# A change to a kernel

A Trainium2 kernel in Tile. Each change is traced through the code before it is run; then its result is given, and at the end why.

## The inputs

From the reference program:

~~~python
kernel_name = 'mk_seq_postln_d1_jaxref_r8_218c4b'
~~~

The reference program's inputs, by name, type and shape:

~~~text
L0_attn_x: float32 [16, 256, 128]
L0_attn_ln0_w: float32 [128]
L0_attn_ln0_b: float32 [128]
L0_attn_ln1_w: float32 [128]
L0_attn_ln1_b: float32 [128]
L0_attn_ln2_w: float32 [128]
L0_attn_ln2_b: float32 [128]
L0_attn_time_decay: float32 [128]
L0_attn_time_first: float32 [128]
L0_attn_tmk: float32 [128]
L0_attn_tmv: float32 [128]
L0_attn_tmr: float32 [128]
L0_attn_Wk: float32 [128, 128]
L0_attn_Wv: float32 [128, 128]
L0_attn_Wr: float32 [128, 128]
L0_attn_Wo: float32 [128, 128]
L0_attn_cmk: float32 [128]
L0_attn_cmr: float32 [128]
L0_attn_Wfk: float32 [512, 128]
L0_attn_Wfr: float32 [128, 128]
L0_attn_Wfv: float32 [128, 512]
L0_ffn_Ws1: float32 [128, 512]
L0_ffn_bs1: float32 [512]
L0_ffn_Ws2: float32 [256, 128]
L0_ffn_bs2: float32 [128]
L0_ffn_We1: float32 [12, 128, 768]
L0_ffn_be1: float32 [12, 768]
L0_ffn_We2: float32 [12, 384, 128]
L0_ffn_be2: float32 [12, 128]
L0_ffn_Wr: float32 [128, 12]
L0_ffn_br: float32 [12]
~~~

## The kernel

This version passes the check below. Parts that the changes do not touch are left out, as marked.

~~~python
from contextlib import ExitStack
import concourse.bass as bass
import concourse.tile as tile
from concourse import mybir
from concourse._compat import with_exitstack
from concourse.masks import make_identity
FP = mybir.dt.float32
I32 = mybir.dt.int32
U32 = mybir.dt.uint32
AF = mybir.ActivationFunctionType
ALU = mybir.AluOpType
ET = mybir.EngineType
AX = mybir.AxisListType
B, T, C = 16, 256, 128
N = B * T
GT = 512
G = N // GT
NS = GT // 128
NB = GT // T
NSUB = N // 128
H = 4 * C
NH = H // 128
NE = 12
HS = 2 * C
HR = 3 * C
JR = HR // 128
JS = HS // 128
TAU = 1.5
EPS = 1e-5
COLS = ["ln1_w", "ln1_b", "ln2_w", "ln2_b", "time_decay", "time_first", "tmk", "tmv", "tmr", "cmk", "cmr"]
NCOL = len(COLS)
OFF_BS1 = NCOL
NCOLS = OFF_BS1 + 2 * JS
NROW = 2 * C + NE
W = 132
RPE = N + 128
NBLK = 2 * N // 128 + NE - 1
NDUMP = NBLK - 2 * N // 128
W1 = 2 * HR + 2 * JR
WB = 32
LATE = (5, 6, 7)
FULL = {g: -(-max(0, 2 * GT * (g + 1) - 127 * NE) // 128) for g in (2, 4, 6)}
FULL[G - 1] = NBLK
SLOTS = {"wide": 31, "bank": 8, "s": 20, "m": 26, "pay": 2, "xb": 14, "b3": 8, "w1": 7}
DEPTH = 5
class Value:
    def __init__(self, kind, spare=0):
        self.spare = spare
        self.kind, self.tile, self.writers, self.readers, self.uses = kind, None, [], [], 0
    def __getitem__(self, key):
        return self.tile[key]
class Job:
    pass
class Plan:
    SEM, TABLE, RATE = 0.15, 1.28, 0.21
    def __init__(self, slots):
        self.free = {k: [(0.0, i, t) for i, t in enumerate(ts)] for k, ts in slots.items()}
        self.jobs = []
    def new(self, kind, spare=0):
        return Value(kind, spare)
    def job(self, engine, us, run, reads=(), writes=(), rank=0, table=None, kb=0, lag=0.0, after=()):
        j = Job()
        j.engine, j.us, j.run, j.rank, j.table, j.kb, j.lag = engine, us, run, rank, table, kb, lag
        j.values = list(dict.fromkeys([*reads, *writes]))
        deps = list(after)
        for v in reads:
            deps += v.writers
        for v in writes:
            deps += v.readers
        j.deps = list(dict.fromkeys(deps))
        for v in reads:
            v.readers.append(j)
        for v in writes:
            if v in reads:
                v.readers, v.writers = [], [j]
            else:
                v.writers.append(j)
        for v in j.values:
            v.uses += 1
        j.number = len(self.jobs)
        self.jobs.append(j)
        return j
    def emit(self, switch, emitted):
# ... lines 84 to 93 left out
        table, dma, done = None, 0.0, 0
        while done < len(self.jobs):
# ... lines 96 to 129 left out
            if j.kb:
                dma = max(dma, end + 1.2) + j.kb / 1000 / self.RATE
                end = max(dma + 0.5, end + j.lag)
            j.start, j.end = start, end
            for v in j.values:
                v.uses -= 1
                if v.uses == 0 and v.kind in self.free:
                    self.free[v.kind].append((end + self.SEM, v.slot, v.tile))
                    v.tile = None
            for o in heirs.get(j, ()):
                left[o] -= 1
                if left[o] == 0:
                    t = max(d.end + (0.0 if d.engine == o.engine and not d.kb else self.SEM) for d in o.deps)
                    ready[o.engine].append((t, o))
            done += 1
class Held(Value):
    def __init__(self, t):
        super().__init__(None)
        self.tile = self if t is None else t
@with_exitstack
def rwkv_moe_kernel(
    ctx: ExitStack,
    tc: tile.TileContext,
    x: bass.AP,
    cols: bass.AP,
    rows: bass.AP,
    wsq: bass.AP,
    wfk: bass.AP,
    wfv: bass.AP,
    wr: bass.AP,
    ws1: bass.AP,
    ws2: bass.AP,
    we1: bass.AP,
    we2: bass.AP,
    b2: bass.AP,
    out: bass.AP,
):
    nc = tc.nc
    PE, ACT, DVE, POOL, SP = "PE", "ACT", "DVE", "POOL", "SP"
    const = ctx.enter_context(tc.tile_pool(name="const", bufs=1))
    psum = ctx.enter_context(tc.tile_pool(name="psum", bufs=1, space=bass.MemoryType.PSUM))
    dram = ctx.enter_context(tc.tile_pool(name="dram", bufs=1, space=bass.MemoryType.DRAM))
    rows_x = dram.tile([NE * RPE + NDUMP * 128, W], FP, tag="rows_x", name="rows_x")
    res = dram.tile([2 * N + (NE + NDUMP) * 128, C], FP, tag="res", name="res")
    shapes = {
        "wide": [128, NB * (T + 1)], "bank": [128, GT], "s": [128, 16], "m": [128, 128],
        "pay": [128, NS, 2, W], "xb": [128, W], "b3": [128, JR, 128], "w1": [128, W1],
    }
    P = Plan({
        k: [(psum if k == "bank" else const).tile(shapes[k], FP, tag=f"{k}{i}", name=f"{k}_{i}") for i in range(n)]
        for k, n in SLOTS.items()
    })
    new, job = P.new, P.job
    def flat(t):
        return t[:, 0:GT]
    def seq(t):
        return t[:, 0:GT].rearrange("p (b t) -> p b t", t=T)
    def seq1(t):
        return t[:, 0 : NB * (T + 1)].rearrange("p (b t) -> p b t", t=T + 1)
    def was(t):
        return seq1(t)[:, :, 0:T]
    def now(t):
        return seq1(t)[:, :, 1:]
    def sub(t):
        return t[:, 0:GT].rearrange("p (s c) -> p s c", c=128)
    def xview(a, g):
        return a[g * GT : (g + 1) * GT, :].rearrange("(s p) c -> p s c", p=128)
    def held(shape, name, dtype=FP):
        return const.tile(shape, dtype, tag=name, name=name)
    X = [new("wide") for _ in range(G)]
    def load_x(g):
        job(SP, 0.35, lambda: nc.sync.dma_start(out=sub(X[g]), in_=xview(x, g)), (), (X[g],), rank=-90 + 20 * g, kb=256)
    rows_sb = held([128, NROW], "rows_sb")
    cols_sb = held([128, NCOLS], "cols_sb")
    wsq_sb = held([128, 5, C], "wsq_sb")
    wfk_sb = held([128, H], "wfk_sb")
    wfv_sb = held([128, NH, C], "wfv_sb")
    wr_sb = held([128, NE], "wr_sb")
    b2_sb = held([128, NS, C], "b2_sb")
    ws1_sb = held([128, 2 * HS], "ws1_sb")
    ws2_sb = held([128, JS, C], "ws2_sb")
    we2_sb = held([128, NE, JR, C], "we2_sb")
    rows_v, cols_v, wsq_v, wo_v = Held(rows_sb), Held(cols_sb), Held(wsq_sb), Held(wsq_sb)
    job(ACT, 0.45, lambda: nc.scalar.dma_start(out=cols_sb, in_=cols), (), (cols_v,), -99, kb=8)
    job(
        ACT, 0.45, lambda: nc.scalar.dma_start(out=rows_sb, in_=rows.partition_broadcast(128)), (), (rows_v,), -98, kb=134
    )
    def load(dst, src, value, rank, kb):
        job(SP, 0.35, lambda: nc.sync.dma_start(out=dst, in_=src), (), (value,), rank, kb=kb)
    wfk_v, wfv_v, wr_v, ws1_v, ws2_v, we2_v = (Held(t) for t in (wfk_sb, wfv_sb, wr_sb, ws1_sb, ws2_sb, we2_sb))
    load(wsq_sb, wsq, wsq_v, -60, 320)
    load(wfk_sb, wfk, wfk_v, 12, 256)
    load(wfv_sb, wfv, wfv_v, 13, 256)
    load(wr_sb, wr, wr_v, 25, 6)
    load(ws1_sb, ws1, ws1_v, 26, 256)
    load(ws2_sb, ws2, ws2_v, 27, 128)
    load(we2_sb, we2, we2_v, 80, 2304)
    def col(name):
        i = COLS.index(name)
        return cols_sb[:, i : i + 1]
    ident = held([128, 128], "ident")
    power = held([128, NS], "power")
    nc.gpsimd.memset(power, -0.5)
    make_identity(nc, ident)
    def ramp(name, p, pattern, base, by_partition):
        n = 1
        for _, k in pattern:
            n *= k
        i = held([p, n], name + "_i", I32)
        f = held([p, n], name)
        def run():
            nc.gpsimd.iota(i, pattern=pattern, base=base, channel_multiplier=by_partition)
            nc.gpsimd.tensor_copy(f, i)
        v = Held(f)
        job(POOL, 0.5, run, (), (v,), 20)
        return f, v
    iota_f, iota_v = ramp("iota_e", 128, [[1, NE]], 0, 0)
    epart, epart_v = ramp("epart", 128, [[RPE // 128, NE]], 0, 0)
    iota_b, iota_b_v = ramp("iota_b", 1, [[1, NBLK]], 0, 0)
    dest = held([128, NSUB, 2], "dest", I32)
    dest_v = Held(dest)
    job(
        POOL, 0.3, lambda: nc.gpsimd.iota(dest, pattern=[[128, NSUB], [N, 2]], base=0, channel_multiplier=1),
        (), (dest_v,), 21,
    )
    before, ones = held([128, 128], "before"), held([128, 128], "ones")
    counting = Held(before)
    def triangle():
        nc.gpsimd.memset(before, 1.0)
        nc.gpsimd.affine_select(
            out=before, in_=before, compare_op=ALU.is_gt, fill=0.0, base=0, pattern=[[1, 128]], channel_multiplier=-1
        )
        nc.gpsimd.memset(ones, 1.0)
    job(POOL, 0.7, triangle, (), (counting,), 22)
    gw = held([128, G, NS, WB], "gw")
    gw_v = [Held(gw) for _ in range(G)]
    def gate_columns():
        nc.gpsimd.memset(gw, 0.0)
        nc.gpsimd.memset(gw[:, :, :, NE : NE + 1], 1.0)
    job(POOL, 1.1, gate_columns, (), gw_v, 24)
    b2_v = Held(b2_sb)
    job(POOL, 0.5, lambda: nc.gpsimd.memset(b2_sb, 0.0), (), (b2_v,), 23)
    for s in range(NS):
        job(
            SP, 0.35, lambda s=s: nc.sync.dma_start(out=b2_sb[s * WB : s * WB + NE + 1, s, :], in_=b2),
            (b2_v,), (b2_v,), 28, kb=7,
        )
    fill = held([128, NE + NDUMP, W], "fill")
    fill_v = Held(fill)
    def zero_rows():
        nc.gpsimd.memset(fill, 0.0)
        nc.gpsimd.iota(
            fill.bitcast(I32)[:, :, C + 1], pattern=[[128, NE + NDUMP]], base=2 * N, channel_multiplier=1
        )
    def left_over():
        i = nc.sync.dma_start(
            out=rows_x[NE * RPE :, :].rearrange("(b p) w -> p b w", p=128), in_=fill[:, NE:, :]
        )
        apart(i, "rows_x", "rows of no expert")
    def apart(inst, group, reason):
        tc.declare_no_dep(inst.ins, group=group, reason=reason)
        tc.add_to_no_dep_group(group, inst.ins)
    in_rows = [Held(rows_x) for _ in range(G)]
    in_res = Held(res)
    wdec = held([128, 1], "wdec")
    half_u, half_w = held([128, 1], "half_u"), held([128, 1], "half_w")
    wdec_v = Held(wdec)
    def decay():
        nc.vector.tensor_scalar(half_u, col("time_first"), -0.5, None, ALU.mult)
        nc.vector.tensor_scalar(half_w, wdec, -0.5, None, ALU.mult)
        nc.vector.tensor_scalar(wdec, wdec, -1.0, None, ALU.mult)
    job(ACT, 0.2, lambda: nc.scalar.activation(wdec, col("time_decay"), AF.Exp), (cols_v,), (wdec_v,), -97, "E")
    job(DVE, 0.45, decay, (wdec_v,), (wdec_v,), 5)
    job(DVE, 0.25, lambda: nc.vector.tensor_scalar(wsq_sb[:, 3, :], wsq_sb[:, 3, :], 0.5, None, ALU.mult), (wsq_v,), (wo_v,), 17)
    job(DVE, 0.4, lambda: nc.vector.tensor_scalar(wfv_sb, wfv_sb, 0.5, None, ALU.mult), (wfv_v,), (wfv_v,), 18)
    ln0_w = rows_sb[:, 0:C].unsqueeze(1).to_broadcast([128, NS, C])
    ln0_b = rows_sb[:, C : 2 * C].unsqueeze(1).to_broadcast([128, NS, C])
    br_row = rows_sb[:, 2 * C : 2 * C + NE]
    wrow = wdec.to_broadcast([128, T])
    class Rank:
        def __init__(self, base):
            self.base, self.n = base, 0
        def __call__(self):
            self.n += 1
            return self.base + self.n
    def normalize(r, src, dst, view):
        st, nm = new("s"), new("s")
        def stats():
            for q in range(NS // 2):
                nc.vector.bn_stats(
                    st[:, 6 * q : 6 * q + 6], sub(src)[:, 2 * q : 2 * q + 2, :].rearrange("p s c -> p c s")
                )
        def roots():
            by = st[:, 0 : 3 * NS].rearrange("p (s k) -> p s k", k=3)
            rs, nb = nm[:, 0:NS], nm[:, NS : 2 * NS]
            nc.gpsimd.tensor_scalar(rs, by[:, :, 2], 1.0 / C, EPS, ALU.mult, ALU.add)
            nc.gpsimd.tensor_tensor(rs, rs, power, ALU.pow)
            nc.gpsimd.tensor_scalar(nb, by[:, :, 1], -1.0, None, ALU.mult)
            nc.gpsimd.tensor_tensor(nb, nb, rs, ALU.mult)
        def apply():
            for s in range(NS):
                nc.scalar.activation(
                    view(dst)[:, s, :], sub(src)[:, s, :], AF.Identity,
                    bias=nm[:, NS + s : NS + s + 1], scale=nm[:, s : s + 1],
                )
        job(DVE, 0.78, stats, (src,), (st,), r())
        job(POOL, 2.1, roots, (st,), (nm,), r())
        return job(ACT, 1.65, apply, (src, nm) if src is not dst else (nm, src), (dst,), r())
    def transposed(r, src, view):
        ps = new("bank")
        def run():
            for s in range(NS):
                nc.tensor.transpose(ps[:, s * 128 : (s + 1) * 128], view(src)[:, s, :], ident)
        job(PE, 0.8, run, (src,), (ps,), r())
        return ps
    def shifted(r, src, scale, bias):
        ht = new("wide")
        job(POOL, 0.1, lambda: nc.gpsimd.memset(seq1(ht)[:, :, 0:1], 0.0), (), (ht,), r(), after=src.writers)
        ps = transposed(r, src, sub)
        job(
            ACT, 0.77, lambda: nc.scalar.activation(now(ht), seq(ps), AF.Identity, bias=bias, scale=scale),
            (ps,), (ht,), r(),
        )
        return ht
    def mixed(r, ht, names):
        dh = new("wide")
        job(DVE, 0.69, lambda: nc.vector.tensor_tensor(seq(dh), now(ht), was(ht), ALU.subtract), (ht,), (dh,), r())
        got = []
        for n in names:
            t = new("wide")
            job(
                DVE, 0.75,
                lambda t=t, n=n: nc.vector.scalar_tensor_tensor(seq(t), seq(dh), col(n), was(ht), ALU.mult, ALU.add),
                (dh, ht), (t,), r(),
            )
            got.append(t)
        return got
    def dve(r, us, run, reads, writes):
        return job(DVE, us, run, reads, writes, r())
    def act(r, us, run, reads, writes, table=None):
        return job(ACT, us, run, reads, writes, r(), table)
    def scans(t, a, b, first, op0, op1):
        for i in range(NB):
            nc.vector.tensor_tensor_scan(t[:, i, :], a(i), b(i), first, op0, op1)
    totals = held([128, G * NS + 1, NE], "totals")
    total_v = [Held(totals) for _ in range(G + 1)]
    job(POOL, 0.25, lambda: nc.gpsimd.tensor_copy(totals[:, 0, :], epart), (epart_v,), (total_v[0],), 25)
    milestone, deferred, downs = [], [], []
    def block_of(g):
        r = Rank(100 * g)
        load_x(g)
        x1 = new("wide")
        first = normalize(r, X[g], x1, sub)
        if g >= DEPTH:
            first.deps.append(milestone[g - DEPTH])
        dve(r, 0.69, lambda: nc.vector.tensor_tensor(sub(x1), sub(x1), ln0_w, ALU.mult), (x1, rows_v), (x1,))
        dve(r, 0.69, lambda: nc.vector.tensor_tensor(sub(x1), sub(x1), ln0_b, ALU.add), (x1,), (x1,))
        hn = new("wide")
        normalize(r, x1, hn, sub)
        ht = shifted(r, hn, col("ln1_w"), col("ln1_b"))
        kvr = []
        for i, m in enumerate(mixed(r, ht, ["tmk", "tmv", "tmr"])):
            ps, a = new("bank"), new("wide")
            job(
                PE, 0.9,
                lambda i=i, m=m, ps=ps: nc.tensor.matmul(ps[:, :], lhsT=wsq_sb[:, i, :], rhs=flat(m), start=True, stop=True),
                (m, wsq_v), (ps,), r(),
            )
            if i == 0:
                act(r, 0.6, lambda ps=ps, a=a: nc.scalar.activation(flat(a), ps[:, :], AF.Copy), (ps,), (a,))
            elif i == 1:
                job(POOL, 0.1, lambda a=a: nc.gpsimd.memset(seq1(a)[:, :, 0:1], 0.0), (), (a,), r(), after=m.writers)
                act(r, 0.6, lambda ps=ps, a=a: nc.scalar.activation(now(a), seq(ps), AF.Copy), (ps,), (a,))
            else:
                act(r, 0.6, lambda ps=ps, a=a: nc.scalar.activation(flat(a), ps[:, :], AF.Tanh, scale=0.5), (ps,), (a,), "T")
            kvr.append(a)
        k, v, sr = kvr
        pp, bb, keep = new("wide"), new("wide"), new("wide")
        for t, start in ((pp, -1e38), (bb, 1.0), (keep, 0.0)):
            job(
                POOL, 0.1, lambda t=t, start=start: nc.gpsimd.memset(seq1(t)[:, :, 0:1], start), (), (t,), r(),
                after=k.writers,
            )
        d = new("wide")
        dve(
            r, 1.3, lambda: scans(now(pp), lambda i: wrow, lambda i: seq(k)[:, i, :], -1e38, ALU.add, ALU.max), (k, pp, wdec_v), (pp,)
        )
        f1, f2 = new("wide"), new("wide")
# ... lines 418 to 458 left out
        def project():
            for s in range(NS):
                nc.tensor.matmul(sub(wo)[:, s, :], lhsT=sub(sr)[:, s, :], rhs=wsq_sb[:, 3, :], start=True, stop=True)
# ... lines 462 to 482 left out
        def receptance():
            for s in range(NS):
                nc.tensor.matmul(sub(gp)[:, s, :], lhsT=sub(xr)[:, s, :], rhs=wsq_sb[:, 4, :], start=True, stop=True)
        job(PE, 0.95, receptance, (xr, wsq_v), (gp,), r())
        act(r, 0.6, lambda: nc.scalar.activation(flat(gate), gp[:, :], AF.Tanh, scale=0.5), (gp,), (gate,), "T")
        kv = new("bank")
        def values():
            for s in range(NS):
                for c in range(NH):
                    nc.tensor.matmul(
                        sub(kv)[:, s, :], lhsT=sub(kf[c])[:, s, :], rhs=wfv_sb[:, c, :],
                        start=(c == 0), stop=(c == NH - 1),
                    )
# ... lines 496 to 503 left out
        ps, yt = transposed(r, pay, lambda t: t[:, :, 0, 0:C]), new("wide")
# ... lines 505 to 513 left out
    def route(r, g, pay, yt):
# ... lines 515 to 520 left out
        def logits():
            for s in range(NS):
                nc.tensor.matmul(lg3(lgp)[:, s, :], lhsT=sub(yt)[:, s, :], rhs=wr_sb, start=True, stop=True)
# ... lines 524 to 529 left out
        top, at = new("m"), new("m")
        def best():
            for s in range(NS):
                nc.vector.max(top3(top)[:, s, :], lg3(lg)[:, s, :])
                nc.vector.max_index(top3(at.tile.bitcast(U32))[:, s, :], top3(top)[:, s, :], lg3(lg)[:, s, :])
        dve(r, 1.6, best, (lg,), (top, at))
        at_f, hot = new("m"), new("m")
        def one_hot():
            nc.vector.tensor_copy(two(at_f), top3(at.tile.bitcast(U32))[:, :, 0:2])
            nc.vector.tensor_tensor(
                hot3(hot),
                iota_f.unsqueeze(1).to_broadcast([128, NS * 2, NE]),
                at_f[:, 0 : NS * 2].unsqueeze(2).to_broadcast([128, NS * 2, NE]),
                ALU.is_equal,
            )
# ... lines 545 to 551 left out
        def add_up():
            for s in range(NS):
                i = g * NS + s
                nc.gpsimd.tensor_tensor(totals[:, i + 1, :], totals[:, i, :], lg3(both)[:, s, :], ALU.add)
        job(POOL, 1.3, add_up, (both, total_v[g]), (total_v[g + 1],), r())
        rk = new("bank")
        def ranks():
            w = rk[:, 0 : (NS + 1) * NE]
            a = totals[:, g * NS : (g + 1) * NS + 1, :].rearrange("p s e -> p (s e)")
            nc.tensor.matmul(w, lhsT=ones, rhs=a, start=True, stop=False)
            nc.tensor.matmul(w[:, 0 : NS * NE], lhsT=before, rhs=both[:, 0 : NS * NE], start=False, stop=True)
        job(PE, 1.1, ranks, (both, total_v[g], total_v[g + 1], counting), (rk,), r())
        mine, at_row, at_i = new("m"), new("m"), new("m")
        dve(
# ... lines 566 to 568 left out
            ),
            (hot, rk), (mine,),
        )
        dve(r, 0.24, lambda: nc.vector.reduce_sum(at_row[:, 0 : NS * 2], hot3(mine), axis=AX.X), (mine,), (at_row,))
        dve(
            r, 0.19, lambda: nc.vector.tensor_copy(at_i.tile.bitcast(I32)[:, 0 : NS * 2], at_row[:, 0 : NS * 2]),
            (at_row,), (at_i,),
        )
        tw = new("m")
        job(
            POOL, 0.15,
            lambda: nc.gpsimd.tensor_tensor(tw[:, 8 : 8 + NS], top3(top)[:, :, 0], top3(top)[:, :, 1], ALU.subtract),
            (top,), (tw,), r(),
        )
# ... lines 583 to 587 left out
        def gates():
            nc.gpsimd.tensor_scalar(two(tw)[:, :, 0], tw[:, 8 : 8 + NS], 0.5, 0.5, ALU.mult, ALU.add)
            nc.gpsimd.tensor_scalar(two(tw)[:, :, 1], tw[:, 8 : 8 + NS], -0.5, 0.5, ALU.mult, ALU.add)
            nc.gpsimd.tensor_copy(pay[:, :, :, C], two(tw))
            nc.gpsimd.tensor_copy(pay.tile.bitcast(I32)[:, :, :, C + 1], dest[:, g * NS : (g + 1) * NS, :])
            nc.gpsimd.memset(pay[:, :, :, C + 2 :], 0.0)
        job(POOL, 1.2, gates, (tw, dest_v), (tw, pay), r())
        act(r, 0.6, lambda: nc.scalar.copy(pay[:, :, 1, 0:C], pay[:, :, 0, 0:C]), (pay,), (pay,))
        late = Rank(100 * g + (60 if g < G - 1 else 40))
        for s in range(NS):
            for k in range(2):
                def send(s=s, k=k):
                    i = nc.gpsimd.indirect_dma_start(
                        out=rows_x[:, :],
                        out_offset=bass.IndirectOffsetOnAxis(ap=at_i.tile.bitcast(I32)[:, 2 * s + k : 2 * s + k + 1], axis=0),
                        in_=pay[:, s, k, :],
                        in_offset=None,
                    )
                    apart(i, "rows_x", "each token's rows are its own, and behind the full blocks")
                    tc.add_to_no_dep_group(f"rows_x{g}", i.ins)
                job(POOL, 1.0, send, (pay, at_i), (in_rows[g],), late(), kb=66, lag=2.5)
        def spread():
            h = hot4(mine)
            nc.gpsimd.tensor_tensor(h, hot4(hot), two(tw).unsqueeze(3).to_broadcast([128, NS, 2, NE]), ALU.mult)
            nc.gpsimd.tensor_tensor(gw[:, g, :, 0:NE], h[:, :, 0, :], h[:, :, 1, :], ALU.add)
        job(POOL, 0.75, spread, (hot, tw), (mine, gw_v[g]), r())
        if g in FULL:
            plan_blocks(Rank(100 * g + 45), g, rk)
    def shared(r, g, x3, view, yt, after=()):
        acts = []
        for j in range(JS):
            ps = []
            for i in (JS + j, j):
                t = new("bank")
                job(
                    PE, 0.9,
                    lambda t=t, i=i: nc.tensor.matmul(
                        t[:, :], lhsT=ws1_sb[:, i * 128 : (i + 1) * 128], rhs=flat(yt), start=True, stop=True
                    ),
                    (yt, ws1_v), (t,), r(), after=after,
                )
                ps.append(t)
            ge, a = new("wide"), new("wide")
            act(
                r, 0.69,
                lambda j=j, ge=ge, t=ps[0]: nc.scalar.activation(
                    flat(ge), t[:, :], AF.Gelu, bias=cols_sb[:, OFF_BS1 + JS + j : OFF_BS1 + JS + j + 1]
                ),
                (ps[0],), (ge,), "T",
            )
            dve(
                r, 0.75,
                lambda j=j, ge=ge, a=a, t=ps[1]: nc.vector.scalar_tensor_tensor(
                    flat(a), t[:, :], cols_sb[:, OFF_BS1 + j : OFF_BS1 + j + 1], flat(ge), ALU.add, ALU.mult
                ),
                (ps[1], ge), (a,),
            )
            acts.append(a)
        wp, wt = new("bank"), new("m")
        job(
            PE, 0.3,
            lambda: nc.tensor.transpose(wp[:, 0:128], gw[:, g, :, :].rearrange("p s e -> p (s e)"), ident),
            (gw_v[g],), (wp,), r(), after=after,
        )
        dve(r, 0.3, lambda: nc.vector.tensor_copy(wt[:, :], wp[:, 0:128]), (wp,), (wt,))
        ps = new("bank")
        def mix():
            for s in range(NS):
                for j, a in enumerate(acts):
                    nc.tensor.matmul(sub(ps)[:, s, :], lhsT=sub(a)[:, s, :], rhs=ws2_sb[:, j, :], start=(j == 0), stop=False)
                nc.tensor.matmul(sub(ps)[:, s, :], lhsT=wt[:, :], rhs=b2_sb[:, s, :], start=False, stop=True)
        job(PE, 2.9, mix, (*acts, wt, ws2_v, b2_v), (ps,), r())
        dve(
            r, 0.69, lambda: nc.vector.tensor_tensor(sub(X[g]), view(x3), sub(ps), ALU.add), (x3, ps, X[g]), (X[g],)
        )
    cur, cur_v = ramp("cur", 1, [[RPE // 128, NE + 1]], 0, 0)
    full_i, full = held([1, NE], "full_i", I32), held([1, NE], "full")
    fresh, ends, step = held([1, NE], "fresh"), held([1, NE], "ends"), held([1, NE], "step")
    most = max(n - m for n, m in zip(FULL.values(), [0, *FULL.values()]))
    past, b_exp, b_row = held([1, most, NE], "past"), held([1, most], "b_exp"), held([1, most], "b_row")
    end_i = held([1, NE], "end_i", I32)
    def plan_blocks(r, g, rk):
        first = max([n for h, n in FULL.items() if h < g], default=0)
        n = FULL[g] - first
        final = g == G - 1
        table = held([1, 2, n], f"table{g}", I32)
        table_v = Held(table)
        def run():
            last = rk[0:1, NS * NE : (NS + 1) * NE]
            if final:
                nc.vector.tensor_copy(end_i, last)
                nc.vector.tensor_scalar(full_i, last, 127.0, None, ALU.add)
            else:
                nc.vector.tensor_copy(full_i, last)
            nc.vector.tensor_scalar(full_i, full_i, 7, None, ALU.arith_shift_right)
            nc.vector.tensor_copy(full, full_i)
            nc.vector.tensor_tensor(fresh, full, cur[:, 0:NE], ALU.subtract)
            nc.vector.tensor_tensor_scan(ends, ones[0:1, 0:NE], fresh, 0.0, ALU.mult, ALU.add)
            nc.vector.tensor_tensor(step, cur[:, 1 : NE + 1], full, ALU.subtract)
            p, e, w, i = past[:, 0:n, :], b_exp[:, 0:n], b_row[:, 0:n], iota_b[:, 0:n]
            nc.vector.tensor_tensor(
                p, ends.unsqueeze(1).to_broadcast([1, n, NE]), i.unsqueeze(2).to_broadcast([1, n, NE]), ALU.is_le
            )
            nc.vector.reduce_sum(e, p, axis=AX.X)
            nc.vector.tensor_tensor(p, p, step.unsqueeze(1).to_broadcast([1, n, NE]), ALU.mult)
            nc.vector.reduce_sum(w, p, axis=AX.X)
            nc.vector.scalar_tensor_tensor(w, w, cur[:, 0:1], i, ALU.add, ALU.add)
            nc.vector.tensor_scalar(table[:, 1, :], w, 128.0, None, ALU.mult)
            nc.vector.tensor_scalar(table[:, 0, :], e, float(NE - 1), None, ALU.min)
            if not final:
                nc.vector.scalar_tensor_tensor(ends, ends, -1.0, fresh, ALU.mult, ALU.add)
                nc.vector.tensor_scalar(ends, ends, float(n), 0.0, ALU.add, ALU.max)
                nc.vector.tensor_tensor(ends, ends, fresh, ALU.min)
                nc.vector.tensor_tensor(cur[:, 0:NE], cur[:, 0:NE], ends, ALU.add)
        job(DVE, 3.2 if final else 3.0, run, (rk, cur_v, iota_b_v, counting), (table_v, cur_v), r())
        if final:
            def pads():
                for e in range(NE):
                    at = nc.sync.value_load(end_i[0:1, e : e + 1], min_val=e * RPE, max_val=e * RPE + N)
                    i = nc.sync.dma_start(out=rows_x[bass.ds(at, 128), :], in_=fill[:, e, :])
                    apart(i, "rows_x", "behind the expert's tokens")
            job(SP, 7.0, pads, (table_v, fill_v), (in_rows[g],), r(), kb=8, lag=2.0)
        for i in range(n):
            routed(Rank(2000 + 10 * (first + i)), g, i, table, table_v)
    def routed(r, g, b, table, table_v):
        final = g == G - 1
        spare = 0 if final else 4
        xb, w1 = new("xb"), new("w1")
        def load_rows():
            at = nc.sync.value_load(table[0:1, 1, b : b + 1], min_val=0, max_val=NE * RPE + (NDUMP - 1) * 128)
            i = nc.sync.dma_start(out=xb[:, :], in_=rows_x[bass.ds(at, 128), :])
            for later in range(g + 1, G):
                tc.declare_no_dep(i.ins, group=f"rows_x{later}", reason="full blocks lie before later groups' rows")
            if not final:
                tc.add_to_no_dep_group("rows_x", i.ins)
        def load_w1():
            e = nc.sync.value_load(table[0:1, 0, b : b + 1], min_val=0, max_val=NE - 1)
            nc.sync.dma_start(out=w1[:, :], in_=we1[bass.ds(e, 1), :, :].rearrange("o p w -> p (o w)"))
        job(SP, 0.6, load_rows, (*in_rows[: g + 1], table_v), (xb,), r(), kb=66)
        job(SP, 0.6, load_w1, (table_v,), (w1,), r(), kb=387)
        tp, xt = new("bank", spare), new("m")
        job(PE, 0.17, lambda: nc.tensor.transpose(tp[:, 0:128], xb[:, 0:C], ident), (xb,), (tp,), r())
        act(r, 0.22, lambda: nc.scalar.copy(xt[:, :], tp[:, 0:128]), (tp,), (xt,))
        hs = []
        for o in (JR, 0):
            h = new("bank", spare)
            def up(h=h, o=o):
                for j in range(JR):
                    nc.tensor.matmul(
                        sub(h)[:, j, :], lhsT=w1[:, (o + j) * 128 : (o + j + 1) * 128], rhs=xt[:, :], start=True, stop=True
                    )
            job(PE, 0.73, up, (w1, xt), (h,), r())
            hs.append(h)
        ge, a = new("b3"), new("b3")
        def gelu():
            for j in range(JR):
                o = 2 * HR + JR + j
                nc.scalar.activation(ge[:, j, :], sub(hs[0])[:, j, :], AF.Gelu, bias=w1[:, o : o + 1])
        def product():
            for j in range(JR):
                o = 2 * HR + j
                nc.vector.scalar_tensor_tensor(
                    a[:, j, :], sub(hs[1])[:, j, :], w1[:, o : o + 1], ge[:, j, :], ALU.add, ALU.mult
                )
        act(r, 0.9, gelu, (hs[0], w1), (ge,), "T")
        dve(r, 0.88, product, (hs[1], w1, ge), (a,))
        y, yb = new("bank", spare), new("m")
        def down():
            e = nc.tensor.value_load(table[0:1, 0, b : b + 1], min_val=0, max_val=NE - 1)
            for j in range(JR):
                nc.tensor.matmul(
                    y[:, 0:C], lhsT=a[:, j, :], rhs=we2_sb[:, bass.ds(e, 1), j, :].rearrange("p o c -> p (o c)"),
                    start=(j == 0), stop=(j == JR - 1),
                )
        downs.append(job(PE, 0.72, down, (a, table_v, we2_v), (y,), r()))
        dve(r, 0.34, lambda: nc.vector.tensor_scalar(yb[:, :], y[:, 0:C], xb[:, C : C + 1], None, ALU.mult), (y, xb), (yb,))
        def send():
            i = nc.gpsimd.indirect_dma_start(
                out=res[:, :],
                out_offset=bass.IndirectOffsetOnAxis(ap=xb.tile.bitcast(I32)[:, C + 1 : C + 2], axis=0),
                in_=yb[:, :],
                in_offset=None,
            )
            apart(i, "res", "each token's rows are its own")
        job(POOL, 0.97, send, (yb, xb), (in_res,), r(), kb=64, lag=2.5)
    for g in range(G):
        block_of(g)
        if g == 0:
            job(POOL, 2.8, zero_rows, (), (fill_v,), 130, after=milestone)
            job(SP, 0.35, left_over, (fill_v,), (in_rows[0],), 131, kb=726)
    for g, yt in deferred:
        shared(Rank(3900 + 10 * g), g, X[g], sub, yt, downs[-1:])
    for g in range(G):
        r = Rank(4000 + 20 * g)
        for k in range(2):
            rv = new("wide")
            job(
                SP, 0.35,
                lambda k=k, g=g, rv=rv: nc.sync.dma_start(
                    out=sub(rv), in_=res[k * N + g * GT : k * N + (g + 1) * GT, :].rearrange("(s p) c -> p s c", p=128)
                ),
                (in_res,), (rv,), r(), kb=256,
            )
            dve(
                r, 0.69, lambda g=g, rv=rv: nc.vector.tensor_tensor(flat(X[g]), flat(X[g]), flat(rv), ALU.add),
                (X[g], rv), (X[g],),
            )
        o = new("wide")
        normalize(r, X[g], o, sub)
        job(SP, 0.35, lambda g=g, o=o: nc.sync.dma_start(out=xview(out, g), in_=sub(o)), (o,), (), r(), kb=256)
    sets = {"E": "natural_log_exp_and_others", "T": "gelu_and_others"}
    last, seen = [], [len(nc.cur_bb.bb.instructions)]
    def in_order(j):
        traced = nc.cur_bb.bb.instructions
        if j.engine == POOL:
            for i in traced[seen[0] :]:
                if i.engine == ET.Pool:
                    is_dma = i.opcode == "DMACopy"
                    for before in last[:1] if is_dma else last:
                        tc.add_manual_dep(
                            i, before.name,
                            mybir.DependencyInfo(mybir.DependencyClass.NoSync, mybir.DependencyReason.DATA),
                            reason="the plan's order",
                        )
                    last[:] = [*last, i] if is_dma else [i]
        seen[0] = len(traced)
    with tc.manual_schedule(engines={ET.PE, ET.SP, ET.Activation, ET.DVE}):
        P.emit(lambda t: nc.scalar.preload_act_table_set(sets[t]), in_order)
def kernel(**inputs):
# ... lines 817 to 839 left out
    args = [
        nc.dram_tensor(n, v.shape, mybir.dt.from_np(v.dtype), kind="ExternalInput").ap() for n, v in arrays.items()
    ]
    args.append(nc.dram_tensor("out", (N, C), FP, kind="ExternalOutput").ap())
# ... lines 844 to 848 left out
~~~

## The check

Each version is built for the chip and then run in the instruction-level simulator with its race detector on. The run must end, and the outputs must be finite and agree with the reference within bounds. A version can fail by a data race, a semaphore race, a deadlock, NaN or inf, wrong values, a read of memory that it has not written, or a refusal by the build. The simulator fills memory that was never written with NaN and refuses most reads of bytes that still belong to an earlier tile. Tile gives a tile its slot at its first write; tiles of one tag take their slots in the order in which the code first writes them, while other ready work may be reordered; a deadlock over slots is found when the kernel is built. The race detector takes semaphore waits and drains, with what follows from them, as order. Queue order serves between TensorE's matmuls and transposes, except in the row-tile case below; on another engine it does not order a compute instruction's write after an earlier compute instruction's read, whatever the distance. It also counts as data races, when nothing orders them, two engines on one PSUM bank and 32-partition quadrant, reads included; two matmuls from different row tiles of one tiling mode into one bank and quadrant; and two Pool instructions in which different Q7 cores both read or both write the same 16 partitions, the cores being counted from each operand's start partition. A wait on an engine's compute instruction covers its earlier compute instructions. Most reads of SBUF or PSUM bytes last written under another tensor's name are refused, padding included.

## Change 1, to the kernel above

~~~diff
--- before.py
+++ after.py
@@ -35,12 +35,12 @@
 W = 132
 RPE = N + 128
 NBLK = 2 * N // 128 + NE - 1
-NDUMP = NBLK - 2 * N // 128
 W1 = 2 * HR + 2 * JR
 WB = 32
 LATE = (5, 6, 7)
 FULL = {g: -(-max(0, 2 * GT * (g + 1) - 127 * NE) // 128) for g in (2, 4, 6)}
 FULL[G - 1] = NBLK
+REST = NBLK - FULL[6]
 SLOTS = {"wide": 31, "bank": 8, "s": 20, "m": 26, "pay": 2, "xb": 14, "b3": 8, "w1": 7}
 DEPTH = 5
 class Value:
@@ -169,8 +169,8 @@
     const = ctx.enter_context(tc.tile_pool(name="const", bufs=1))
     psum = ctx.enter_context(tc.tile_pool(name="psum", bufs=1, space=bass.MemoryType.PSUM))
     dram = ctx.enter_context(tc.tile_pool(name="dram", bufs=1, space=bass.MemoryType.DRAM))
-    rows_x = dram.tile([NE * RPE + NDUMP * 128, W], FP, tag="rows_x", name="rows_x")
-    res = dram.tile([2 * N + (NE + NDUMP) * 128, C], FP, tag="res", name="res")
+    rows_x = dram.tile([NE * RPE, W], FP, tag="rows_x", name="rows_x")
+    res = dram.tile([2 * N + REST * 128, C], FP, tag="res", name="res")
     shapes = {
         "wide": [128, NB * (T + 1)], "bank": [128, GT], "s": [128, 16], "m": [128, 128],
         "pay": [128, NS, 2, W], "xb": [128, W], "b3": [128, JR, 128], "w1": [128, W1],
@@ -244,8 +244,10 @@
         job(POOL, 0.5, run, (), (v,), 20)
         return f, v
     iota_f, iota_v = ramp("iota_e", 128, [[1, NE]], 0, 0)
-    epart, epart_v = ramp("epart", 128, [[RPE // 128, NE]], 0, 0)
-    iota_b, iota_b_v = ramp("iota_b", 1, [[1, NBLK]], 0, 0)
+    epart, epart_v = ramp("epart", 128, [[RPE // 128, NE]], 1, 0)
+    iota_p, iota_p_v = ramp("iota_p", 128, [[0, 1]], 0, 1)
+    iota_b, iota_b_v = ramp("iota_b", 128, [[1, REST]], 0, 0)
+    aside, aside_v = ramp("aside", 128, [[128, REST]], 2 * N, 1)
     dest = held([128, NSUB, 2], "dest", I32)
     dest_v = Held(dest)
     job(
@@ -274,18 +276,16 @@
             SP, 0.35, lambda s=s: nc.sync.dma_start(out=b2_sb[s * WB : s * WB + NE + 1, s, :], in_=b2),
             (b2_v,), (b2_v,), 28, kb=7,
         )
-    fill = held([128, NE + NDUMP, W], "fill")
+    fill = held([128, W], "fill")
     fill_v = Held(fill)
     def zero_rows():
         nc.gpsimd.memset(fill, 0.0)
-        nc.gpsimd.iota(
-            fill.bitcast(I32)[:, :, C + 1], pattern=[[128, NE + NDUMP]], base=2 * N, channel_multiplier=1
-        )
-    def left_over():
+    def in_front():
         i = nc.sync.dma_start(
-            out=rows_x[NE * RPE :, :].rearrange("(b p) w -> p b w", p=128), in_=fill[:, NE:, :]
-        )
-        apart(i, "rows_x", "rows of no expert")
+            out=rows_x[:, :].rearrange("(e r) w -> r e w", r=RPE)[0:128],
+            in_=fill[:, :].unsqueeze(1).to_broadcast([128, NE, W]),
+        )
+        apart(i, "rows_x", "rows of no token")
     def apart(inst, group, reason):
         tc.declare_no_dep(inst.ins, group=group, reason=reason)
         tc.add_to_no_dep_group(group, inst.ins)
@@ -374,7 +374,7 @@
     totals = held([128, G * NS + 1, NE], "totals")
     total_v = [Held(totals) for _ in range(G + 1)]
     job(POOL, 0.25, lambda: nc.gpsimd.tensor_copy(totals[:, 0, :], epart), (epart_v,), (total_v[0],), 25)
-    milestone, deferred, downs = [], [], []
+    milestone, deferred, sends = [], [], [[] for _ in range(G)]
     def block_of(g):
         r = Rank(100 * g)
         load_x(g)
@@ -605,6 +605,7 @@
                     )
                     apart(i, "rows_x", "each token's rows are its own, and behind the full blocks")
                     tc.add_to_no_dep_group(f"rows_x{g}", i.ins)
+                    sends[g].append(i.ins)
                 job(POOL, 1.0, send, (pay, at_i), (in_rows[g],), late(), kb=66, lag=2.5)
         def spread():
             h = hot4(mine)
@@ -612,8 +613,8 @@
             nc.gpsimd.tensor_tensor(gw[:, g, :, 0:NE], h[:, :, 0, :], h[:, :, 1, :], ALU.add)
         job(POOL, 0.75, spread, (hot, tw), (mine, gw_v[g]), r())
         if g in FULL:
-            plan_blocks(Rank(100 * g + 45), g, rk)
-    def shared(r, g, x3, view, yt, after=()):
+            plan_blocks(r, g, rk)
+    def shared(r, g, x3, view, yt):
         acts = []
         for j in range(JS):
             ps = []
@@ -624,7 +625,7 @@
                     lambda t=t, i=i: nc.tensor.matmul(
                         t[:, :], lhsT=ws1_sb[:, i * 128 : (i + 1) * 128], rhs=flat(yt), start=True, stop=True
                     ),
-                    (yt, ws1_v), (t,), r(), after=after,
+                    (yt, ws1_v), (t,), r(),
                 )
                 ps.append(t)
             ge, a = new("wide"), new("wide")
@@ -647,7 +648,7 @@
         job(
             PE, 0.3,
             lambda: nc.tensor.transpose(wp[:, 0:128], gw[:, g, :, :].rearrange("p s e -> p (s e)"), ident),
-            (gw_v[g],), (wp,), r(), after=after,
+            (gw_v[g],), (wp,), r(),
         )
         dve(r, 0.3, lambda: nc.vector.tensor_copy(wt[:, :], wp[:, 0:128]), (wp,), (wt,))
         ps = new("bank")
@@ -660,53 +661,62 @@
         dve(
             r, 0.69, lambda: nc.vector.tensor_tensor(sub(X[g]), view(x3), sub(ps), ALU.add), (x3, ps, X[g]), (X[g],)
         )
-    cur, cur_v = ramp("cur", 1, [[RPE // 128, NE + 1]], 0, 0)
-    full_i, full = held([1, NE], "full_i", I32), held([1, NE], "full")
-    fresh, ends, step = held([1, NE], "fresh"), held([1, NE], "ends"), held([1, NE], "step")
-    most = max(n - m for n, m in zip(FULL.values(), [0, *FULL.values()]))
-    past, b_exp, b_row = held([1, most, NE], "past"), held([1, most], "b_exp"), held([1, most], "b_row")
-    end_i = held([1, NE], "end_i", I32)
+    cur, cur_v = ramp("cur", 128, [[RPE // 128, NE + 1]], 1, 0)
+    full_i, full = held([128, NE], "full_i", I32), held([128, NE], "full")
+    fresh, ends, step = held([128, NE], "fresh"), held([128, NE], "ends"), held([128, NE], "step")
+    past, picked = held([128, REST, NE], "past"), held([128, REST, NE], "picked")
+    b_exp, b_row, b_last = held([128, REST], "b_exp"), held([128, REST], "b_row"), held([128, REST], "b_last")
+    tail_row, tail_step = held([128, NE + 1], "tail_row"), held([128, NE], "tail_step")
+    guard, tail_v = held([128, REST], "guard", I32), Held(tail_row)
+    guard_v = Held(guard)
+    job(POOL, 0.1, lambda: nc.gpsimd.memset(tail_row, 0.0), (), (tail_v,), 25)
     def plan_blocks(r, g, rk):
         first = max([n for h, n in FULL.items() if h < g], default=0)
         n = FULL[g] - first
         final = g == G - 1
-        table = held([1, 2, n], f"table{g}", I32)
+        table = held([128, 2, n], f"table{g}", I32)
         table_v = Held(table)
         def run():
-            last = rk[0:1, NS * NE : (NS + 1) * NE]
+            last = rk[:, NS * NE : (NS + 1) * NE]
             if final:
-                nc.vector.tensor_copy(end_i, last)
+                nc.vector.tensor_scalar(tail_row[:, 0:NE], last, -128.0, None, ALU.add)
                 nc.vector.tensor_scalar(full_i, last, 127.0, None, ALU.add)
             else:
                 nc.vector.tensor_copy(full_i, last)
             nc.vector.tensor_scalar(full_i, full_i, 7, None, ALU.arith_shift_right)
             nc.vector.tensor_copy(full, full_i)
             nc.vector.tensor_tensor(fresh, full, cur[:, 0:NE], ALU.subtract)
-            nc.vector.tensor_tensor_scan(ends, ones[0:1, 0:NE], fresh, 0.0, ALU.mult, ALU.add)
+            nc.vector.tensor_tensor_scan(ends, ones[:, 0:NE], fresh, 0.0, ALU.mult, ALU.add)
             nc.vector.tensor_tensor(step, cur[:, 1 : NE + 1], full, ALU.subtract)
-            p, e, w, i = past[:, 0:n, :], b_exp[:, 0:n], b_row[:, 0:n], iota_b[:, 0:n]
+            p, q, e, w, i = past[:, 0:n, :], picked[:, 0:n, :], b_exp[:, 0:n], b_row[:, 0:n], iota_b[:, 0:n]
             nc.vector.tensor_tensor(
-                p, ends.unsqueeze(1).to_broadcast([1, n, NE]), i.unsqueeze(2).to_broadcast([1, n, NE]), ALU.is_le
+                p, ends.unsqueeze(1).to_broadcast([128, n, NE]), i.unsqueeze(2).to_broadcast([128, n, NE]), ALU.is_le
             )
             nc.vector.reduce_sum(e, p, axis=AX.X)
-            nc.vector.tensor_tensor(p, p, step.unsqueeze(1).to_broadcast([1, n, NE]), ALU.mult)
-            nc.vector.reduce_sum(w, p, axis=AX.X)
+            nc.vector.tensor_tensor(q, p, step.unsqueeze(1).to_broadcast([128, n, NE]), ALU.mult)
+            nc.vector.reduce_sum(w, q, axis=AX.X)
             nc.vector.scalar_tensor_tensor(w, w, cur[:, 0:1], i, ALU.add, ALU.add)
-            nc.vector.tensor_scalar(table[:, 1, :], w, 128.0, None, ALU.mult)
             nc.vector.tensor_scalar(table[:, 0, :], e, float(NE - 1), None, ALU.min)
-            if not final:
+            if final:
+                nc.vector.tensor_tensor(tail_step, tail_row[:, 1 : NE + 1], tail_row[:, 0:NE], ALU.subtract)
+                nc.vector.tensor_tensor(q, p, tail_step.unsqueeze(1).to_broadcast([128, n, NE]), ALU.mult)
+                nc.vector.reduce_sum(b_last, q, axis=AX.X)
+                nc.vector.tensor_scalar(b_last, b_last, tail_row[:, 0:1], None, ALU.add)
+                nc.vector.tensor_scalar(w, w, 128.0, None, ALU.mult)
+                nc.vector.tensor_tensor(b_last, b_last, w, ALU.min)
+                nc.vector.tensor_copy(table[:, 1, :], b_last)
+                nc.vector.tensor_tensor(w, w, b_last, ALU.subtract)
+                nc.vector.scalar_tensor_tensor(guard, w, iota_p[:, 0:1], aside, ALU.is_gt, ALU.mult)
+            else:
+                nc.vector.tensor_scalar(table[:, 1, :], w, 128.0, None, ALU.mult)
                 nc.vector.scalar_tensor_tensor(ends, ends, -1.0, fresh, ALU.mult, ALU.add)
                 nc.vector.tensor_scalar(ends, ends, float(n), 0.0, ALU.add, ALU.max)
                 nc.vector.tensor_tensor(ends, ends, fresh, ALU.min)
                 nc.vector.tensor_tensor(cur[:, 0:NE], cur[:, 0:NE], ends, ALU.add)
-        job(DVE, 3.2 if final else 3.0, run, (rk, cur_v, iota_b_v, counting), (table_v, cur_v), r())
-        if final:
-            def pads():
-                for e in range(NE):
-                    at = nc.sync.value_load(end_i[0:1, e : e + 1], min_val=e * RPE, max_val=e * RPE + N)
-                    i = nc.sync.dma_start(out=rows_x[bass.ds(at, 128), :], in_=fill[:, e, :])
-                    apart(i, "rows_x", "behind the expert's tokens")
-            job(SP, 7.0, pads, (table_v, fill_v), (in_rows[g],), r(), kb=8, lag=2.0)
+        job(
+            DVE, 5.2 if final else 3.0, run, (rk, cur_v, iota_p_v, iota_b_v, aside_v, counting, tail_v),
+            (table_v, cur_v, guard_v), r(),
+        )
         for i in range(n):
             routed(Rank(2000 + 10 * (first + i)), g, i, table, table_v)
     def routed(r, g, b, table, table_v):
@@ -714,10 +724,16 @@
         spare = 0 if final else 4
         xb, w1 = new("xb"), new("w1")
         def load_rows():
-            at = nc.sync.value_load(table[0:1, 1, b : b + 1], min_val=0, max_val=NE * RPE + (NDUMP - 1) * 128)
+            at = nc.sync.value_load(table[0:1, 1, b : b + 1], min_val=0, max_val=NE * RPE - 128)
             i = nc.sync.dma_start(out=xb[:, :], in_=rows_x[bass.ds(at, 128), :])
             for later in range(g + 1, G):
                 tc.declare_no_dep(i.ins, group=f"rows_x{later}", reason="full blocks lie before later groups' rows")
+            for sent in sends[g]:
+                tc.add_manual_dep(
+                    i.ins, sent.name,
+                    mybir.DependencyInfo(mybir.DependencyClass.Sync, mybir.DependencyReason.DATA),
+                    reason="the block's rows",
+                )
             if not final:
                 tc.add_to_no_dep_group("rows_x", i.ins)
         def load_w1():
@@ -725,6 +741,16 @@
             nc.sync.dma_start(out=w1[:, :], in_=we1[bass.ds(e, 1), :, :].rearrange("o p w -> p (o w)"))
         job(SP, 0.6, load_rows, (*in_rows[: g + 1], table_v), (xb,), r(), kb=66)
         job(SP, 0.6, load_w1, (table_v,), (w1,), r(), kb=387)
+        to, col_to = xb, C + 1
+        if final:
+            to, col_to = new("s"), 0
+            dve(
+                r, 0.17,
+                lambda: nc.vector.tensor_tensor(
+                    to.tile.bitcast(I32)[:, 0:1], xb.tile.bitcast(I32)[:, C + 1 : C + 2], guard[:, b : b + 1], ALU.max
+                ),
+                (xb, guard_v), (to,),
+            )
         tp, xt = new("bank", spare), new("m")
         job(PE, 0.17, lambda: nc.tensor.transpose(tp[:, 0:128], xb[:, 0:C], ident), (xb,), (tp,), r())
         act(r, 0.22, lambda: nc.scalar.copy(xt[:, :], tp[:, 0:128]), (tp,), (xt,))
@@ -759,24 +785,24 @@
                     y[:, 0:C], lhsT=a[:, j, :], rhs=we2_sb[:, bass.ds(e, 1), j, :].rearrange("p o c -> p (o c)"),
                     start=(j == 0), stop=(j == JR - 1),
                 )
-        downs.append(job(PE, 0.72, down, (a, table_v, we2_v), (y,), r()))
+        job(PE, 0.72, down, (a, table_v, we2_v), (y,), r())
         dve(r, 0.34, lambda: nc.vector.tensor_scalar(yb[:, :], y[:, 0:C], xb[:, C : C + 1], None, ALU.mult), (y, xb), (yb,))
         def send():
             i = nc.gpsimd.indirect_dma_start(
                 out=res[:, :],
-                out_offset=bass.IndirectOffsetOnAxis(ap=xb.tile.bitcast(I32)[:, C + 1 : C + 2], axis=0),
+                out_offset=bass.IndirectOffsetOnAxis(ap=to.tile.bitcast(I32)[:, col_to : col_to + 1], axis=0),
                 in_=yb[:, :],
                 in_offset=None,
             )
             apart(i, "res", "each token's rows are its own")
-        job(POOL, 0.97, send, (yb, xb), (in_res,), r(), kb=64, lag=2.5)
+        job(POOL, 0.97, send, (yb, to), (in_res,), r(), kb=64, lag=2.5)
     for g in range(G):
         block_of(g)
         if g == 0:
-            job(POOL, 2.8, zero_rows, (), (fill_v,), 130, after=milestone)
-            job(SP, 0.35, left_over, (fill_v,), (in_rows[0],), 131, kb=726)
+            job(POOL, 0.5, zero_rows, (), (fill_v,), 30)
+            job(SP, 0.35, in_front, (fill_v,), (in_rows[0],), 131, kb=811)
     for g, yt in deferred:
-        shared(Rank(3900 + 10 * g), g, X[g], sub, yt, downs[-1:])
+        shared(Rank(3900 + 10 * g), g, X[g], sub, yt)
     for g in range(G):
         r = Rank(4000 + 20 * g)
         for k in range(2):
~~~

### Trace

1. The hunks in order.
- Constants: `NDUMP` removed; `REST = NBLK - FULL[6]` added.
- DRAM: `rows_x` shrinks to `NE*RPE` rows; `res` has `2N + REST*128` rows.
- Ramps: `epart` base 1; new `iota_p`, `aside`; `iota_b` becomes [128, REST].
- `fill` is [128, W], zeros only; `in_front` replaces `left_over`.
- `sends` replaces `downs` and collects the scatter DMAs.
- `plan_blocks` takes the route rank; `shared` loses `after`.
- Planning tiles go to 128 partitions; new `picked`, `b_last`, `tail_row`, `tail_step`, `guard`; `pads` removed.
- `load_rows`: new bound, manual Sync edges on `sends[g]`.
- Final blocks: offsets `to = max(dest, guard)`, in an "s" slot.
- Rank of `zero_rows`.
Partly left out: block_of, emit, kernel, route.

2. Constants. N=4096, RPE=4224=33·128, NBLK=64+11=75. FULL[2]=ceil(1548/128)=13, FULL[4]=ceil(3596/128)=29, FULL[6]=ceil(5644/128)=45, FULL[7]=75. REST=30. The n per call is 13, 16, 16, 30, all within REST. For the final call n=30, so `b_last`, `guard` and `aside` match `w` in shape. `res` has 8192+3840=12032 rows, and the largest `aside` is 8192+128·29+127=12031.

3. Row layout. `totals[:,0,:]` is `epart` = 33e+1 on every partition. The `ones` matmul sums 128 partitions: 128·(33e+1) = 4224e+128. Tokens of expert e start 128 rows into its region and reach at most 4224e+128+4095, inside the region. `cur` also starts at 33e+1, so the block units agree. `in_front` writes rows 4224e..4224e+127 with zeros from `fill`. The destination names each row once, and the source broadcast is allowed by the Trainium skill, "DMA: Bandwidth & Descriptors", which says a source may repeat. `lhsT=ones` makes `rk[:, NS*NE:]` equal on all partitions, and the `before` matmul touches only columns 0..47, so reading 128 partitions of `last` is sound.

4. Non-final tables. `w` for a block of expert E telescopes to cur[E] + (i − ends[E−1]), with `q` now holding the product in place of `p`. Full blocks available after group g number at least ceil((1024(g+1) − 1524)/128), which is FULL[g]; the common offset of one block cancels in `fresh`. These blocks hold only sent rows.

5. Final table. `tail_row[e] = last_e − 128`, `tail_row[12] = 0` from the memset. `b_last` telescopes to `tail_row[E]`, then takes `min` with 128w.
- Full block: 128w+128 ≤ last, so the start is 128w, the difference is 0, and `guard` is 0.
- Partial block: example count 300, E=0, last=428, third block 128w=384, `tail_row`=300. Rows 300..427 are read; the difference is 84; partitions 0..83 go to `aside`, and partitions 84..127 are rows 384..427, the new tokens. Each token is sent once.
- Count below 128: the early partitions are front zero rows, exactly those with p < difference.
- Surplus block (E=12): the start is min(0, 128w)=0, the zero rows. w ≥ cur[12]=397, so all partitions are guarded. The expert is clamped to 11.
Σ ceil(count/128) ≤ 75, so 30 final blocks suffice. The largest start is last−128 ≤ 50688−128, the new `max_val`. No row past `last` is read, so removing `pads` leaves no unwritten read.

6. The `max` on int32. `dest` < 8192 ≤ `aside`, so a guarded partition takes its aside row and an unguarded one keeps `dest`. All values are below 2^24, exact in the fp32 ALU. `guard` is int32 written from `(w > iota_p)·aside`; all operands are SBUF starting at partition 0, and the pointer scalar is fp32. Aside rows differ by block and partition, so indices are unique. The readback covers only rows below 8192. `to` column 0 is written before the send reads it, and the closure's `to` is fixed before emission.

7. Planner values. `guard_v` is written by all four plan jobs without being read, so its writers accumulate and the final `max` jobs follow all four. Non-final jobs are created before any reader, so no cycle forms. `tail_v` is read only, while the final run writes columns 0..11 after the Pool memset; Tile tracks the tile and orders that pair. `xb` stays held until `max` and the `yb` multiply finish; dropping it from `send` is matched by the offsets moving to `to`. For non-final blocks `to` is `xb`, as before.

8. Order on `rows_x`: who orders a load after the writes? The load is declared independent only of `rows_x{later}`. In the printed lines it makes no such declaration against group "rows_x"; it only joins that group when not final, which exempts writers traced afterwards. The planner puts every load after the writers of `in_rows[:g+1]`, including `in_front` through `in_rows[0]`. Does Tile still hold `in_front` and earlier groups' sends as writers when a load is traced, given that the sends are exempt from each other? The Trainium skill does not say. The printed evidence: the loop `for sent in sends[g]` adds Sync edges for group g only. Sends of group g−1 (for g=2, group 1) have no manual edge. The same page warns that DMAs on one queue do not complete in order. `apart` is applied to writers only, and the printed lines give a load no exemption from those sends.

9. Final loads are not in group "rows_x". With `pads` gone, all writers of `rows_x` (`in_front`, sends 0..7) are traced before them, so no write follows these reads. The wait that went with `pads` (final loads after pads, pads after the table) is replaced by `table_v` and `sends[7]`. `sends[g]` is filled at emission, and the job dependency on `in_rows[g]` ensures it is full by then.

10. Slots and scheduling. `shared` for late groups no longer waits on the last `down`, so it competes earlier for "bank" and "wide". Its values free as its jobs run, and running earlier releases `yt` sooner. Final blocks have `spare` 0. An extra "s" value lives from `max` to `send`, 20 slots, and at most 14 blocks hold `xb`; a block past its multiply needs only the send to free `to`. The allocation rule sits in left-out emit lines. The changed rank of `plan_blocks` moves priority only.

11. Space. `fill` drops from 23·528=12144 to 528 bytes. Added: `picked` 1440, `past` unchanged at 30·12·4, `aside` pair 240, small tiles under 1 KiB. The total shrinks. PSUM reads of `rk` remain on DVE alone.

12. Weighing. Indices, bounds and values close in steps 2 to 6, and no fault is certain. The riskiest new access is the final load of front rows and overlapped token rows of `rows_x`; it is closed by `in_front` writing `in_rows[0]`, by the `min` with `tail_row`, and by the `sends[g]` Sync edges. The remaining possible faults are a DRAM race against earlier groups' sends (step 8) and a slot stall in the planner (step 10). The forecast is a pass.

Verdict before the run: it passes the check (chance of passing: 70 in 100).

### Result

The version passed the check.

## Why change 1 passed

A near version failed with a data race:

~~~text
RaceCondition: Single-core race (core 0)
WRITE(res_64) without proper synchronization with prior op WRITE(res_64) that updates DMASW4_49 to 224, but this WRITE only waited on DMASW4_49 >= 208. Both are SDMA packets (numbered per (queue, engine) ring, over the whole run, in the order their producers registered them): prior is packet #108 on SWDGE queue 0 (qPoolDynamic) engine 7; current is packet #110 on SWDGE queue 0 (qPoolDynamic) engine 0: different SDMA engines of one queue, and nothing but a waited semaphore orders packets across engines. Remedy: wait the earlier DMA's semaphore before issuing the later one, or keep every packet  [cut]
[cut]
~~~

From that version to this one (the hunks that bear on the fault; 3 others are left out):

~~~diff
--- before.py
+++ after.py
@@ -41,4 +41,5 @@
 FULL = {g: -(-max(0, 2 * GT * (g + 1) - 127 * NE) // 128) for g in (2, 4, 6)}
 FULL[G - 1] = NBLK
+REST = NBLK - FULL[6]
 SLOTS = {"wide": 31, "bank": 8, "s": 20, "m": 26, "pay": 2, "xb": 14, "b3": 8, "w1": 7}
 DEPTH = 5
@@ -170,5 +171,5 @@
     dram = ctx.enter_context(tc.tile_pool(name="dram", bufs=1, space=bass.MemoryType.DRAM))
     rows_x = dram.tile([NE * RPE, W], FP, tag="rows_x", name="rows_x")
-    res = dram.tile([2 * N + 128, C], FP, tag="res", name="res")
+    res = dram.tile([2 * N + REST * 128, C], FP, tag="res", name="res")
     shapes = {
         "wide": [128, NB * (T + 1)], "bank": [128, GT], "s": [128, 16], "m": [128, 128],
@@ -246,4 +247,6 @@
     epart, epart_v = ramp("epart", 128, [[RPE // 128, NE]], 1, 0)
     iota_p, iota_p_v = ramp("iota_p", 128, [[0, 1]], 0, 1)
+    iota_b, iota_b_v = ramp("iota_b", 128, [[1, REST]], 0, 0)
+    aside, aside_v = ramp("aside", 128, [[128, REST]], 2 * N, 1)
     dest = held([128, NSUB, 2], "dest", I32)
     dest_v = Held(dest)
@@ -278,5 +281,4 @@
     def zero_rows():
         nc.gpsimd.memset(fill, 0.0)
-        nc.gpsimd.iota(fill.bitcast(I32)[:, C + 1 : C + 2], pattern=[[0, 1]], base=2 * N, channel_multiplier=1)
     def in_front():
         i = nc.sync.dma_start(
@@ -663,7 +665,9 @@
     full_i, full = held([128, NE], "full_i", I32), held([128, NE], "full")
     fresh, ends, step = held([128, NE], "fresh"), held([128, NE], "ends"), held([128, NE], "step")
-    past, b_exp, b_row = held([128, 2, NE], "past"), held([128, 1], "b_exp"), held([128, 2], "b_row")
+    past, picked = held([128, REST, NE], "past"), held([128, REST, NE], "picked")
+    b_exp, b_row, b_last = held([128, REST], "b_exp"), held([128, REST], "b_row"), held([128, REST], "b_last")
     tail_row, tail_step = held([128, NE + 1], "tail_row"), held([128, NE], "tail_step")
-    tail_v = Held(tail_row)
+    guard, tail_v = held([128, REST], "guard", I32), Held(tail_row)
+    guard_v = Held(guard)
     job(POOL, 0.1, lambda: nc.gpsimd.memset(tail_row, 0.0), (), (tail_v,), 25)
     def plan_blocks(r, g, rk):
@@ -685,26 +689,33 @@
             nc.vector.tensor_tensor_scan(ends, ones[:, 0:NE], fresh, 0.0, ALU.mult, ALU.add)
             nc.vector.tensor_tensor(step, cur[:, 1 : NE + 1], full, ALU.subtract)
-            p, q, e, w = past[:, 0, :], past[:, 1, :], b_exp[:, 0:1], b_row[:, 0:1]
-            nc.vector.tensor_scalar(p, ends, iota_p[:, 0:1], None, ALU.is_le)
+            p, q, e, w, i = past[:, 0:n, :], picked[:, 0:n, :], b_exp[:, 0:n], b_row[:, 0:n], iota_b[:, 0:n]
+            nc.vector.tensor_tensor(
+                p, ends.unsqueeze(1).to_broadcast([128, n, NE]), i.unsqueeze(2).to_broadcast([128, n, NE]), ALU.is_le
+            )
             nc.vector.reduce_sum(e, p, axis=AX.X)
-            nc.vector.tensor_tensor(q, p, step, ALU.mult)
+            nc.vector.tensor_tensor(q, p, step.unsqueeze(1).to_broadcast([128, n, NE]), ALU.mult)
             nc.vector.reduce_sum(w, q, axis=AX.X)
-            nc.vector.scalar_tensor_tensor(w, w, cur[:, 0:1], iota_p[:, 0:1], ALU.add, ALU.add)
+            nc.vector.scalar_tensor_tensor(w, w, cur[:, 0:1], i, ALU.add, ALU.add)
+            nc.vector.tensor_scalar(table[:, 0, :], e, float(NE - 1), None, ALU.min)
             if final:
-                last_row = b_row[:, 1:2]
                 nc.vector.tensor_tensor(tail_step, tail_row[:, 1 : NE + 1], tail_row[:, 0:NE], ALU.subtract)
-                nc.vector.tensor_tensor(q, p, tail_step, ALU.mult)
-                nc.vector.reduce_sum(last_row, q, axis=AX.X)
-                nc.vector.tensor_tensor(last_row, last_row, tail_row[:, 0:1], ALU.add)
-                nc.vector.scalar_tensor_tensor(table[:, 1:2], w, 128.0, last_row, ALU.mult, ALU.min)
+                nc.vector.tensor_tensor(q, p, tail_step.unsqueeze(1).to_broadcast([128, n, NE]), ALU.mult)
+                nc.vector.reduce_sum(b_last, q, axis=AX.X)
+                nc.vector.tensor_scalar(b_last, b_last, tail_row[:, 0:1], None, ALU.add)
+                nc.vector.tensor_scalar(w, w, 128.0, None, ALU.mult)
+                nc.vector.tensor_tensor(b_last, b_last, w, ALU.min)
+                nc.vector.tensor_copy(table[:, 1, :], b_last)
+                nc.vector.tensor_tensor(w, w, b_last, ALU.subtract)
+                nc.vector.scalar_tensor_tensor(guard, w, iota_p[:, 0:1], aside, ALU.is_gt, ALU.mult)
             else:
-                nc.vector.tensor_scalar(table[:, 1:2], w, 128.0, None, ALU.mult)
-            nc.vector.tensor_scalar(table[:, 0:1], e, float(NE - 1), None, ALU.min)
-            if not final:
+                nc.vector.tensor_scalar(table[:, 1, :], w, 128.0, None, ALU.mult)
                 nc.vector.scalar_tensor_tensor(ends, ends, -1.0, fresh, ALU.mult, ALU.add)
                 nc.vector.tensor_scalar(ends, ends, float(n), 0.0, ALU.add, ALU.max)
                 nc.vector.tensor_tensor(ends, ends, fresh, ALU.min)
                 nc.vector.tensor_tensor(cur[:, 0:NE], cur[:, 0:NE], ends, ALU.add)
-        job(DVE, 2.4, run, (rk, cur_v, iota_p_v, counting, tail_v), (table_v, cur_v), r())
+        job(
+            DVE, 5.2 if final else 3.0, run, (rk, cur_v, iota_p_v, iota_b_v, aside_v, counting, tail_v),
+            (table_v, cur_v, guard_v), r(),
+        )
         for i in range(n):
             routed(Rank(2000 + 10 * (first + i)), g, i, table, table_v)
@@ -727,8 +738,18 @@
                 tc.add_to_no_dep_group("rows_x", i.ins)
         def load_w1():
-            e = nc.sync.value_load(table[b : b + 1, 0:1], min_val=0, max_val=NE - 1)
+            e = nc.sync.value_load(table[0:1, 0, b : b + 1], min_val=0, max_val=NE - 1)
             nc.sync.dma_start(out=w1[:, :], in_=we1[bass.ds(e, 1), :, :].rearrange("o p w -> p (o w)"))
         job(SP, 0.6, load_rows, (*in_rows[: g + 1], table_v), (xb,), r(), kb=66)
         job(SP, 0.6, load_w1, (table_v,), (w1,), r(), kb=387)
+        to, col_to = xb, C + 1
+        if final:
+            to, col_to = new("s"), 0
+            dve(
+                r, 0.17,
+                lambda: nc.vector.tensor_tensor(
+                    to.tile.bitcast(I32)[:, 0:1], xb.tile.bitcast(I32)[:, C + 1 : C + 2], guard[:, b : b + 1], ALU.max
+                ),
+                (xb, guard_v), (to,),
+            )
         tp, xt = new("bank", spare), new("m")
         job(PE, 0.17, lambda: nc.tensor.transpose(tp[:, 0:128], xb[:, 0:C], ident), (xb,), (tp,), r())
@@ -770,10 +791,10 @@
             i = nc.gpsimd.indirect_dma_start(
                 out=res[:, :],
-                out_offset=bass.IndirectOffsetOnAxis(ap=xb.tile.bitcast(I32)[:, C + 1 : C + 2], axis=0),
+                out_offset=bass.IndirectOffsetOnAxis(ap=to.tile.bitcast(I32)[:, col_to : col_to + 1], axis=0),
                 in_=yb[:, :],
                 in_offset=None,
             )
-            apart(i, "res", "each token's rows are its own, and what is worked on twice comes out the same")
-        job(POOL, 0.97, send, (yb, xb), (in_res,), r(), kb=64, lag=2.5)
+            apart(i, "res", "each token's rows are its own")
+        job(POOL, 0.97, send, (yb, to), (in_res,), r(), kb=64, lag=2.5)
     for g in range(G):
         block_of(g)
~~~

The exposed place is the scatter `send` into `res`. `apart(i, "res", ...)` removes Tile's dependency edges among these scatters, so two of them that no other wait orders are sound only if no row is named twice.

A final partial block starts at `min(128w, tail_row)` and rereads rows already sent, or front zero rows. `guard` is `(w > iota_p)·aside`, with `w` now 128w − `b_last`, and the `ALU.max` into `to` diverts exactly those partitions. `aside` is 8192 + 128b + p, distinct per block and at most 12031 of 12032 rows.

The near version had the same `apart`, took offsets straight from `xb`, and had `res` of `2 * N + 128` rows. Overlapped tokens were sent twice, and all filler rows shared the rows `2 * N + p`. Its message shows two writes of `res_64` on SDMA engines 7 and 0, with a wait of 208 against 224, one DMA short. In the printed lines only `send` writes `res`; the message names neither the two blocks nor the rows.

The rule comes from the message, and the Trainium skill, "DMA: Bandwidth & Descriptors", agrees: nothing but a waited semaphore orders packets across engines. Whether the duplicates would spoil outputs on a chip: not run.

The trace in hindsight. The forecast was right. Steps 5 and 6 decided it: each token is sent once, and aside rows differ by block and partition, the property the near version lacked. Step 12 ranked the final load of `rows_x` as riskiest, while the near run shows the `res` scatter under `apart` was the access that broke. Step 8 rested on a guess that Tile keeps read-after-write edges from `in_front` and earlier groups' sends; step 10 rested on left-out `emit` lines. The pass settles both doubts, the `rows_x` race and the slot stall, for the build and the simulator run only.

To carry over. When scatter DMAs are declared independent and a change lets blocks overlap or share filler rows, compute each block's destination indices and check that no row is named by two scatters, even if both would write equal data or rows that nobody reads.
